# A change to a kernel

A Trainium2 kernel in raw Bass. Each change is traced through the code before it is run; then its result is given, and at the end why.

## The kernel

This version passes the check below. Parts that the changes do not touch are left out, as marked.

~~~python
from contextlib import ExitStack
import concourse.bass as bass
from concourse import mybir
F32 = mybir.dt.float32
F32R = mybir.dt.float32r
F16 = mybir.dt.float16
U8 = mybir.dt.uint8
ALU = mybir.AluOpType
ACT = mybir.ActivationFunctionType
AX_X = mybir.AxisListType.X
P = 128
EPS = 1e-5
# ... lines 13 to 15 left out
LEAST = -3.0e38
RANGE16 = 4096.0
def xattn_moe(nc, x, ctx_in, mask, g_x, b_x, g_l, b_l, wq, wkv, wout, g_o, b_o,
              centroids, expert_biases, ws_up, ws_down, w_up, w_down, out):
    B, S, D = x.shape
    T = B * S
    NT = T // P
    KEYS = 2 * S
    KT = KEYS // P
    QT = S // P
    DH = 64
    INNER = wq.shape[1]
    PAIRS = INNER // (2 * DH)
    SCALE = DH ** -0.5
# ... lines 30 to 36 stand in the diff
            return stack.enter_context(nc.semaphore(name))
        def lay(offset, specs):
            made = []
            for name, shape, dt in specs:
                size = 4 if dt in (F32, F32R) else 2 if dt == F16 else 1
                for n in shape[1:]:
                    size *= n
                made.append(nc.alloc_sbuf_tensor_at(name, shape, dt, offset=offset))
                offset += (size + 31) // 32 * 32
            return made, offset
        base = (nc.sbuf_base + 31) // 32 * 32
        (ident, one16, ident16, zeros16, cols, stats, mv, rs, shift, tmp, neg_max, p_sum, p_scaled, p_rinv,
         ), top = lay(base, [
            ("ident", [P, P], F32), ("one16", [P, P], F16), ("ident16", [P, P], F16), ("zeros16", [P, 512], F16),
            ("cols", [P, 4], F32), ("stats", [P, 2 * NT, 6], F32), ("mv", [P, 2 * NT, 2], F32),
# ... lines 52 to 71 stand in the diff
            ("wqT", [P, PAIRS, P], F32), ("wkT", [P, PAIRS, 2, P], F32),
        ])
        (sc, prob, p_hi, p_lo, probT, ao_hi, ao_lo), end2 = lay(step_base, [
            ("sc", [P, 2, KEYS], F32), ("prob", [P, TILES, KEYS], F32),
# ... lines 76 to 83 stand in the diff
            ("wo_s", [P, PAIRS, P], F32), ("mask_u8", [P, B, S], U8),
        ])
# ... lines 86 to 114 stand in the diff
        V_BANKS = (0, 1, 6, 7)
        CHUNKS = 2 * B * KT
# ... lines 117 to 125 left out
        s_late = sem("s_late")
        s_wup, s_wdn = sem("s_wup"), sem("s_wdn")
        s_mst, s_wst = sem("s_mst"), sem("s_wst")
        s_vst = [sem(f"s_vst{b}") for b in range(B)]
        s_pool = sem("s_pool")
        s_dve = sem("s_dve")
# ... lines 132 to 145 left out
        s_phi, s_plo, s_pT, s_pTsb = sem("s_phi"), sem("s_plo"), sem("s_pT"), sem("s_pTsb")
        s_av, s_aohi, s_aolo, s_wout = sem("s_av"), sem("s_aohi"), sem("s_aolo"), sem("s_wout")
# ... lines 148 to 157 stand in the diff
                                                   sem("s_shi"), sem("s_slo"), sem("s_sd"))
        s_wu, s_wd, s_pchain = sem("s_wu"), sem("s_wd"), sem("s_pchain")
# ... lines 160 to 170 stand in the diff
            def load_tokens(half):
                for b in (2 * half, 2 * half + 1):
# ... lines 173 to 181 left out
            sp.dma_start(mask_u8[:, :, :],
                         mask.rearrange("(o b) s -> o b s", o=1).broadcast_to([P, B, S])).then_inc(s_mask, 16)
# ... lines 184 to 189 left out
            def stage_v(pair, b):
                sp.dma_start(v_st[:, b, :, :], v_all[:, b * KT:(b + 1) * KT, bass.ds(pair * P, P)])\
                    .then_inc(s_vst[b], 16)
# ... lines 193 to 232 left out
        LATE = 16 * 7
        @block.gpsimd
        def _(pool):
# ... lines 236 to 245 left out
            pool.tensor_tensor(wv_lo[:, :], wkv_s[:, INNER:2 * INNER], wv_hi[:, :].bitcast(F32),
                               ALU.subtract).then_inc(s_wvlo, 1)
            pool.wait_ge(s_wohi, 1)
            pool.tensor_tensor(w_all[:, :, 5, :], wo_s[:, :, :], w_all[:, :, 4, :].bitcast(F32),
                               ALU.subtract).then_inc(s_wolo, 1)
# ... lines 251 to 254 left out
            def split_high(pr, step_in_pair, t, guard=True):
                if t % 2 == 0:
                    pool.wait_ge(s_rinv, pr * (2 * B) + (step_in_pair * 2 + t // 2 + 1))
                if guard:
                    pool.wait_ge(s_pT, pr * (B * TILES) + ((step_in_pair - 1) * TILES + t + 1))
                pool.tensor_tensor(p_hi[:, t, :], prob[:, t, :],
                                   p_rinv[:, t:t + 1].broadcast_to([P, KEYS]), ALU.mult).then_inc(s_phi, 1)
# ... lines 262 to 267 left out
            for b in range(B - 1):
                for t in range(TILES):
                    split_high(PAIRS - 1, b + 1, t)
# ... lines 271 to 278 stand in the diff
                pool.affine_select(out=sel16[:, :, :], in_=sel16[:, :, :], compare_op=ALU.not_equal,
                                   fill=1.0 / RANGE16, base=-part * E, pattern=[[-1, E], [0, FF]],
                                   channel_multiplier=1).then_inc(s_sel, 1)
# ... lines 282 to 288 stand in the diff
                pool.tensor_copy(hi, w[:, bass.ds(f * P, P)]).then_inc(s_pchain, 1)
                pool.wait_ge(s_pchain, n + 1)
                pool.sem_inc(s_held, 1)
                pool.tensor_tensor(lo, w[:, bass.ds(f * P, P)], hi.bitcast(F32), ALU.subtract)\
                    .then_inc(done, 1)
            def split_up(f, u, n, guard=True):
                if guard:
                    pool.wait_ge(s_u, f - 1)
                split(up_cols, wu_hi[:, u, :], wu_lo[:, u, :], f, n, s_wu)
            def split_down(f, u, n, guard=True):
# ... lines 299 to 317 stand in the diff
            act.dma_start(wq_s[:, :], wq).then_inc(s_wq, 16)
            act.dma_start(wkv_s[:, INNER:2 * INNER], wkv[:, INNER:2 * INNER]).then_inc(s_wv, 16)
# ... lines 320 to 324 left out
            def evac_wk(g):
                act.wait_ge(s_tp, g + 1)
                for head in range(2):
                    cut = slice(head * DH, (head + 1) * DH)
                    act.activation(wkT[cut, 4 * g:4 * g + 4, head, :],
                                   ps[cut, SCORE_BANK + g, :].rearrange("p (r c) -> p r c", r=4),
                                   ACT.Copy).then_inc(s_wT, 1)
            def evac_wq(g):
                act.wait_ge(s_tp, g + 3)
                act.activation(wqT[:, 4 * g:4 * g + 4, :],
                               ps[:, SCORE_BANK + 2 + g, :].rearrange("p (r c) -> p r c", r=4),
                               ACT.Copy).then_inc(s_wT, 1)
            def normalise_context(b):
                if b % 2 == 0:
                    act.wait_ge(s_shift, b // 2 + 1)
                for q in range(QT):
                    j = b // 2 * NT + 4 + b % 2 * QT + q
                    ins = act.activation(tok[:, b, q, :], tok[:, b, q, :], ACT.Identity,
# ... lines 343 to 380 left out
            def exp(k, t, guard=True):
# ... lines 382 to 384 left out
                act.activation(prob[:, t, :], sc[:, t % 2, :], ACT.Exp, bias=neg_max[:, t:t + 1],
                               scale=-1.0, accum_out=p_sum[:, t:t + 1]).then_inc(s_exp, 1)
            def evac_t(k, step, t):
# ... lines 388 to 391 left out
                act.activation(probT[:, head, :, qt * P:(qt + 1) * P],
                               ps[:, T_BANK + t % 2, :].rearrange("p (k c) -> p k c", k=KT),
                               ACT.Copy).then_inc(s_pTsb, 1)
            def ao_high(step):
                act.wait_ge(s_av, step + 2)
                act.wait_ge(s_wout, step + 1)
                act.activation(ao_hi[:, :], ps[:, AV_BANK, 0:S], ACT.Copy).then_inc(s_aohi, 1)
            def q_high(c, quarter, bank=Q_BANK):
                act.wait_ge(s_q, c + 1)
                head, half = quarter % 2, quarter // 2
                act.activation(q_hi[:, head, half * 512:(half + 1) * 512], ps[:, bank, :],
                               ACT.Copy).then_inc(s_qhi, 1)
            for what, n in OPENING:
# ... lines 405 to 407 left out
                        .then_inc(s_vact, 1)
                elif what == "q":
# ... lines 410 to 415 stand in the diff
                    k = pr * (B * TILES) + b * TILES
                    more = not (last and b == B - 1)
# ... lines 418 to 422 left out
                    if more:
                        exp(k + (2 * TILES - 1), TILES - 1)
# ... lines 425 to 481 stand in the diff
                skip = not (start and stop)
                pe.matmul(o, a_hi, b_hi, start=start, stop=False, skip_group_check=skip)
                pe.matmul(o, a_hi, b_lo, start=False, stop=False, skip_group_check=skip)
                return pe.matmul(o, a_lo, b_hi, start=False, stop=stop, skip_group_check=skip)
            pe.wait_ge(s_pool, 8)
            for g, (w, loaded) in enumerate(((wkv_s, s_wk), (wkv_s, s_wk), (wq_s, s_wq), (wq_s, s_wq))):
                pe.wait_ge(loaded, 16)
                for j in range(4):
                    r = 4 * (g % 2) + j
                    mm = pe.transpose(ps[:, SCORE_BANK + g, j * P:(j + 1) * P], w[:, r * P:(r + 1) * P],
                                      ident[:, :])
                mm.then_inc(s_tp, 1)
            def transpose_tokens(b):
# ... lines 495 to 498 left out
                for j in range(KT):
                    mm = pe.transpose(ps[:, AV_BANK + b % 2, j * P:(j + 1) * P], tok[:, b, j, :],
                                      ident[:, :])
                mm.then_inc(s_kvtp, 1)
# ... lines 503 to 553 left out
            for n in range(2):
                mm = pe.matmul(ps[:, OUT_BANK + n, :], zeros16[:, 0:P], zeros16[:, :], start=True, stop=True)
            mm.then_inc(s_wout, 1)
            pe.sem_inc(s_av, 1)
            def transpose_p(k, t):
                pe.wait_ge(s_plo, k + 1)
                pe.wait_ge(s_pTsb, k + 1)
                for j in range(KT):
                    cut = slice(j * P, (j + 1) * P)
                    o = ps[:, T_BANK + t % 2, cut]
                    pe.matmul(o, p_hi[:, t, cut], ident16[:, :], start=True, stop=False)
                    mm = pe.matmul(o, p_lo[:, t, cut], ident16[:, :], start=False, stop=True)
                mm.then_inc(s_pT, 1)
            def attend(pr, step, b):
                pe.wait_ge(s_pTsb, step * TILES + (TILES + 2))
                pe.wait_ge(s_vst[b], pr * 16 + 16)
                pe.wait_ge(s_aolo, step + 1)
                for j in range(KT):
                    for head in range(2):
                        cut = slice(head * DH, (head + 1) * DH)
                        mm = pe.matmul(ps[cut, AV_BANK, 0:S], v_st[:, b, j, cut], probT[:, head, j, :],
                                       start=(j == 0), stop=(j == KT - 1), skip_group_check=True)
                mm.then_inc(s_av, 1)
            def project(step, b):
                pe.wait_ge(s_aolo, step + 2)
# ... lines 579 to 584 stand in the diff
                    k = pr * (B * TILES) + b * TILES
                    more = not (last and b == B - 1)
                    for t in range(TILES):
                        transpose_p(k + t, t)
                        if t == 1 and not (first and b == 0):
# ... lines 590 to 595 stand in the diff
                                pe.wait_ge(s_qlo, pr * 4 + 6)
# ... lines 597 to 605 left out
            with pe.Fori(1, PAIRS - 1) as pr:
# ... lines 607 to 636 stand in the diff
                for half in range(2):
                    cut = slice(half * 512, (half + 1) * 512)
                    mm = three(ps[:, U_BANK + 2 * u + half, :], wu_hi[:, u, :], wu_lo[:, u, :],
                               xf_hi[:, cut], xf_lo[:, cut])
                mm.then_inc(s_u, 1)
            def spread(f, guard=True):
                if guard:
                    pe.wait_ge(s_h, f)
                w = sel16[:, :, :].rearrange("p e f -> p (e f)")[:, bass.ds(f * P, P)]
                for half in range(2):
# ... lines 647 to 673 stand in the diff
            mm.then_inc(s_cwt, 1)
            pe.wait_ge(s_sel, 3)
# ... lines 676 to 693 stand in the diff
                mm.then_inc(s_yt, 1)
        @block.vector
        def _(dve):
            count = [0]
            def chain(ins):
                ins.then_inc(s_dve, 1)
                count[0] += 1
            def chained():
                dve.wait_ge(s_dve, count[0])
            chain(dve.memset(mask_add[:, :, S:KEYS], 0.0))
            def inverse_std(w, done, at=0):
                r, v, t = rs[:, at:at + w], tmp[:, 0, at:at + w], tmp[:, 1, at:at + w]
                dve.wait_ge(*done)
                chain(dve.reciprocal(r, r))
                chained()
                chain(dve.tensor_tensor(t, r, r, ALU.mult))
                chained()
                chain(dve.tensor_tensor(t, t, v, ALU.mult))
                chained()
                chain(dve.tensor_scalar(t, t, -0.5, 1.5, ALU.mult, ALU.add))
                chained()
                chain(dve.tensor_tensor(r, r, t, ALU.mult))
                chained()
            def moments(tiles, at=0):
                for j, tile in enumerate(tiles, at):
                    chain(dve.bn_stats(stats[:, j, :], tile))
                chained()
                for j in range(at, at + len(tiles)):
                    chain(dve.bn_aggr(mv[:, j, :], stats[:, j, :]))
                chained()
            def normalise(o, tile, j):
                return dve.tensor_scalar(o, tile, mv[:, j, 0:1], rs[:, j:j + 1], ALU.subtract, ALU.mult)
# ... lines 726 to 795 left out
            def ao_low(step):
                dve.wait_ge(s_aohi, step + 1)
                dve.tensor_tensor(ao_lo[:, :], ps[:, AV_BANK, 0:S], ao_hi[:, :].bitcast(F32),
                                  ALU.subtract).then_inc(s_aolo, 1)
            def q_low(c, quarter, bank=Q_BANK):
                dve.wait_ge(s_qhi, c + 1)
                head, half = quarter % 2, quarter // 2
                cut = slice(half * 512, (half + 1) * 512)
                dve.tensor_tensor(q_lo[:, head, cut], ps[:, bank, :], q_hi[:, head, cut].bitcast(F32),
                                  ALU.subtract).then_inc(s_qlo, 1)
# ... lines 806 to 808 left out
            for what, n in OPENING:
                if what == "v" and n % 2:
                    dve.wait_ge(s_v, n + 1)
                    dve.tensor_copy(v_all[:, n // 2, 512:1024], ps[:, V_BANKS[n % 4], :]).then_inc(s_vdve, 1)
                elif what == "q":
                    q_low(n, n, T_BANK + n % 2)
                elif what == "s":
                    mask_scores(n, n, guard=n >= 2)
                elif what == "i":
# ... lines 818 to 823 stand in the diff
                    step = pr * B + b
# ... lines 825 to 831 left out
                    if more:
# ... lines 833 to 837 left out
                        invert(kk + 1, 2)
# ... lines 839 to 844 stand in the diff
            dve.sem_inc(s_aolo, 1)
# ... lines 846 to 907 stand in the diff
            chain(dve.tensor_scalar(w_sum[:, 0, :], w_sum[:, 0, :], COMBINE_EPS, 1.0 / RANGE16, ALU.add, ALU.mult))
# ... lines 909 to 914 left out
            chain(dve.tensor_copy(cw16[:, :, 0, :], combine[:, :, :]))
            chained()
# ... lines 917 to 934 stand in the diff
            h_low(0, 0)
            with dve.Fori(0, FT // 2 - 1) as i:
                weigh(i * 2 + 2, 0)
                h_low(i * 2 + 1, 1)
# ... lines 939 to 946 stand in the diff
                                  ps[:, 2 + half, :].rearrange("p (j d) -> p j d", j=4),
                                  x1[:, 4 * half:4 * half + 4, :], ALU.add).then_inc(s_y, 1)
# ... lines 949 to 969 left out
~~~

## The check

Each version is built for the chip and then run in the instruction-level simulator with its race detector on. The run must end, and the outputs must be finite and agree with the reference within bounds. A version can fail by a data race, a semaphore race, a deadlock, NaN or inf, wrong values, a read of memory that it has not written, or a refusal by the build. The simulator fills memory that was never written with NaN and refuses most reads of bytes that still belong to an earlier tile.

## Change 1, to the kernel above

~~~diff
--- before.py
+++ after.py
@@ -30,7 +30,8 @@
     E, _, FF = w_up.shape
     FT = E * FF // P
     TILES = 2 * QT
-    assert D == P and TILES == 4 and KEYS == 512
+    LEAD = 10
+    assert D == P and TILES == 4 and KEYS == 512 and NT == 8 and LEAD % 2 == 0
     stack = ExitStack()
     with stack:
         def sem(name):
@@ -52,20 +53,6 @@
             ("rs", [P, 2 * NT], F32), ("shift", [P, 2 * NT], F32), ("tmp", [P, 2, 2 * NT], F32),
             ("neg_max", [P, TILES], F32), ("p_sum", [P, TILES], F32), ("p_scaled", [P, TILES], F32), ("p_rinv", [P, TILES], F32),
         ])
-        late_base = top
-        (w_all, kv_hi, kv_lo, q_hi, q_lo), top = lay(top, [
-            ("w_all", [P, PAIRS, 6, P], F32R),
-            ("kv_hi", [P, B, KEYS], F32R), ("kv_lo", [P, B, KEYS], F32R),
-            ("q_hi", [P, 2, T], F32R), ("q_lo", [P, 2, T], F32R),
-        ])
-        late_end = top
-        (m_st, wo_st, v_st, mask_add), top = lay(top, [
-            ("m_st", [P, 4, P], F32R), ("wo_st", [P, 2, P], F32R),
-            ("v_st", [P, B, KT, P], F32), ("mask_add", [P, B, KEYS], F32),
-        ])
-        v_base = top
-        (v_all,), top = lay(top, [("v_all", [P, B * KT, INNER], F32)])
-        v_end = top
         step_base = top
         (tok, x_in, kvT, wqT, wkT), end1 = lay(step_base, [
             ("tok", [P, B, KT, P], F32), ("x_in", [P, NT, P], F32), ("kvT", [P, B, KEYS], F32),
@@ -76,8 +63,16 @@
             ("p_hi", [P, TILES, KEYS], F16), ("p_lo", [P, TILES, KEYS], F16),
             ("probT", [P, 2, KT, S], F32), ("ao_hi", [P, S], F32R), ("ao_lo", [P, S], F32R),
         ])
-        top = max(end1, end2)
-        raw_base = top
+        v_base = max(end1, end2)
+        (v_all, w_all, kv_hi, kv_lo, q_hi, q_lo, m_st, wo_st, v_st, mask_add), raw_base = lay(v_base, [
+            ("v_all", [P, B * KT, INNER], F32),
+            ("w_all", [P, PAIRS, 6, P], F32R),
+            ("kv_hi", [P, B, KEYS], F32R), ("kv_lo", [P, B, KEYS], F32R),
+            ("q_hi", [P, 2, T], F32R), ("q_lo", [P, 2, T], F32R),
+            ("m_st", [P, 4, P], F32R), ("wo_st", [P, 2, P], F32R),
+            ("v_st", [P, B, KT, P], F32), ("mask_add", [P, B, KEYS], F32),
+        ])
+        v_end = v_base + B * KT * INNER * 4
         (wq_s, wkv_s, wv_hi, wv_lo, wo_s, mask_u8), end1 = lay(raw_base, [
             ("wq_s", [P, INNER], F32), ("wkv_s", [P, 2 * INNER], F32),
             ("wv_hi", [P, INNER], F32R), ("wv_lo", [P, INNER], F32R),
@@ -86,29 +81,33 @@
         (wup_s, wdn_s), end2 = lay(raw_base, [
             ("wup_s", [P, E, FF], F32), ("wdn_s", [P, FT, P], F32),
         ])
-        assert max(end1, end2) <= nc.sbuf_usable_end, (max(end1, end2), nc.sbuf_usable_end)
-        (sel16, x_res, go_row, bo_row, bias_row, cent, centT, wsu, wsd, wsu_hi, wsu_lo, wsd_hi, wsd_lo,
-         outT, x1, xh, xfT, xf_hi, xf_lo, aff, biased, left, gate, combine, w_sum, top8, cw16, cwT16),\
-            end = lay(v_base, [
-                ("sel16", [P, E, FF], F16), ("x_res", [P, NT, P], F32), ("go_row", [P, P], F32),
-                ("bo_row", [P, P], F32), ("bias_row", [P, E], F32), ("cent", [E, P], F32),
-                ("centT", [P, E], F32), ("wsu", [P, FF], F32), ("wsd", [FF, P], F32),
-                ("wsu_hi", [P, FF], F32R), ("wsu_lo", [P, FF], F32R),
-                ("wsd_hi", [FF, P], F32R), ("wsd_lo", [FF, P], F32R),
-                ("outT", [P, T], F32), ("x1", [P, NT, P], F32), ("xh", [P, NT, P], F32),
-                ("xfT", [P, T], F32), ("xf_hi", [P, T], F32R), ("xf_lo", [P, T], F32R),
-                ("aff", [P, NT, E], F32), ("biased", [P, NT, E], F32), ("left", [P, NT, E], F32),
-                ("gate", [P, NT, E], F32), ("combine", [P, NT, E], F32), ("w_sum", [P, 2, NT], F32),
-                ("top8", [P, NT, 8], F32), ("cw16", [P, NT, 2, E], F16), ("cwT16", [P, T], F16),
-            ])
-        assert end <= v_end
-        (h, h_hi, h_lo, wu_hi, wu_lo, wd_hi, wd_lo, yT, y_out), end = lay(late_base, [
-            ("h", [P, 2, T], F32), ("h_hi", [P, 2, T], F32R), ("h_lo", [P, 2, T], F32R),
+        (x_res, go_row, bo_row, bias_row, cent, centT, wsu, wsd, wsd_hi, wsd_lo, w_sum, top8, x1, xf_hi,
+         xf_lo), h_base = lay(v_base, [
+            ("x_res", [P, NT, P], F32), ("go_row", [P, P], F32), ("bo_row", [P, P], F32),
+            ("bias_row", [P, E], F32), ("cent", [E, P], F32), ("centT", [P, E], F32),
+            ("wsu", [P, FF], F32), ("wsd", [FF, P], F32), ("wsd_hi", [FF, P], F32R), ("wsd_lo", [FF, P], F32R),
+            ("w_sum", [P, 2, NT], F32), ("top8", [P, NT, 8], F32), ("x1", [P, NT, P], F32),
+            ("xf_hi", [P, T], F32R), ("xf_lo", [P, T], F32R),
+        ])
+        (h,), h_end = lay(h_base, [("h", [P, FT, T], F32)])
+        over = -(-(h_end - raw_base) // (P * 4))
+        assert over <= FT - LEAD and h_base + T * 4 <= v_end
+        (outT,), _ = lay(h_base, [("outT", [P, T], F32)])
+        (yT, y_out), _ = lay(h_base, [("yT", [P, T], F32), ("y_out", [P, NT, P], F32)])
+        SCRATCH = 10
+        (xh, xfT, hs, biased, left, gate, combine, cw16), end3 = lay(h_base + (FT - SCRATCH) * T * 4, [
+            ("xh", [P, NT, P], F32), ("xfT", [P, T], F32), ("hs", [FF, T], F32),
+            ("biased", [P, NT, E], F32), ("left", [P, NT, E], F32),
+            ("gate", [P, NT, E], F32), ("combine", [P, NT, E], F32), ("cw16", [P, NT, 2, E], F16),
+        ])
+        assert SCRATCH <= FT - LEAD and end3 <= raw_base
+        (sel16, h_hi, h_lo, cwT16, wd_hi, wd_lo, wu_hi, wu_lo, wsu_hi, wsu_lo), end3 = lay(step_base, [
+            ("sel16", [P, E, FF], F16), ("h_hi", [P, 2, T], F32R), ("h_lo", [P, 2, T], F32R),
+            ("cwT16", [P, T], F16), ("wd_hi", [P, 2, P], F32R), ("wd_lo", [P, 2, P], F32R),
             ("wu_hi", [P, 2, P], F32R), ("wu_lo", [P, 2, P], F32R),
-            ("wd_hi", [P, 2, P], F32R), ("wd_lo", [P, 2, P], F32R),
-            ("yT", [P, T], F32), ("y_out", [P, NT, P], F32),
+            ("wsu_hi", [P, FF], F32R), ("wsu_lo", [P, FF], F32R),
         ])
-        assert end <= late_end
+        assert end3 <= v_base
         ps = stack.enter_context(nc.psum_tensor("ps", [P, 8, 512], F32))
         OUT_BANK, SCORE_BANK, T_BANK, AV_BANK, Q_BANK = 0, 2, 4, 6, 7
         U_BANK, CW_BANK, Y_BANK = 2, 6, 0
@@ -148,10 +147,10 @@
         s_q, s_qhi, s_qlo = sem("s_q"), sem("s_qhi"), sem("s_qlo")
         s_outT, s_outTt, s_d2 = sem("s_outT"), sem("s_outTt"), sem("s_d2")
         s_var2, s_std2 = sem("s_var2"), sem("s_std2")
+        s_biased = sem("s_biased")
         s_xh, s_xhT, s_xfT, s_xfhi, s_xflo = (sem("s_xh"), sem("s_xhT"), sem("s_xfT"), sem("s_xfhi"),
                                               sem("s_xflo"))
-        s_cent, s_centT, s_aff, s_affsb, s_eneg = (sem("s_cent"), sem("s_centT"), sem("s_aff"),
-                                                   sem("s_affsb"), sem("s_eneg"))
+        s_cent, s_centT, s_aff, s_sigmoid = sem("s_cent"), sem("s_centT"), sem("s_aff"), sem("s_sigmoid")
         s_xres = sem("s_xres")
         s_cw, s_cwt, s_cwT, s_sel = sem("s_cw"), sem("s_cwt"), sem("s_cwT"), sem("s_sel")
         s_sw, s_su, s_ssilu, s_shi, s_slo, s_sd = (sem("s_sw"), sem("s_su"), sem("s_ssilu"),
@@ -160,11 +159,13 @@
         s_u, s_cwb, s_silu, s_h, s_hhi, s_hlo, s_down = (sem("s_u"), sem("s_cwb"), sem("s_silu"),
                                                          sem("s_h"), sem("s_hhi"), sem("s_hlo"),
                                                          sem("s_down"))
-        s_yT, s_yt, s_y, s_out = sem("s_yT"), sem("s_yt"), sem("s_y"), sem("s_out")
+        s_last = sem("s_last")
+        s_yT, s_yt, s_y, s_out = [sem("s_yT0"), sem("s_yT1")], sem("s_yt"), sem("s_y"), sem("s_out")
         def row(v):
             return v.rearrange("(a d) -> a d", a=1)
         def col(v):
             return v.rearrange("(d a) -> d a", a=1)
+        h_all = h[:, :, :].rearrange("p f t -> p (f t)")
         block = stack.enter_context(nc.Block())
         @block.sync
         def _(sp):
@@ -271,8 +272,13 @@
             pool.wait_ge(s_late, LATE)
             pool.tensor_tensor(x_res[:, :, :], x_res[:, :, :],
                                bo_row[:, :].unsqueeze(1).broadcast_to([P, NT, P]), ALU.add).then_inc(s_xres, 1)
-            for b in range(B):
-                pool.wait_ge(s_vst[b], 16 * PAIRS)
+            pool.wait_ge(s_wout, PAIRS * B + 1)
+            pool.tensor_copy(wsu_hi[:, :], wsu[:, :]).then_inc(s_sw, 1)
+            pool.tensor_copy(wsd_hi[:, :], wsd[:, :]).then_inc(s_sw, 1)
+            pool.wait_ge(s_sw, 2)
+            pool.tensor_tensor(wsu_lo[:, :], wsu[:, :], wsu_hi[:, :].bitcast(F32), ALU.subtract).then_inc(s_sw, 1)
+            pool.tensor_tensor(wsd_lo[:, :], wsd[:, :], wsd_hi[:, :].bitcast(F32), ALU.subtract).then_inc(s_sw, 1)
+            pool.wait_ge(s_wout, PAIRS * B + 1)
             pool.memset(sel16[:, :, :], 0.0).then_inc(s_sel, 1)
             pool.wait_ge(s_sel, 1)
             for part in range(2):
@@ -282,7 +288,6 @@
                 pool.wait_ge(s_sel, part + 2)
             pool.wait_ge(s_wup, 16 * PAIRS)
             pool.wait_ge(s_wdn, 16 * PAIRS)
-            pool.wait_ge(s_wout, PAIRS * B + 1)
             up_cols = wup_s[:, :, :].rearrange("p e f -> p (e f)")
             down_cols = wdn_s[:, :, :].rearrange("p t d -> p (t d)")
             def split(w, hi, lo, f, n, done):
@@ -299,19 +304,18 @@
                 if guard:
                     pool.wait_ge(s_down, f - 1)
                 split(down_cols, wd_hi[:, u, :], wd_lo[:, u, :], f, n, s_wd)
-            split_up(0, 0, 0, guard=False)
-            split_up(1, 1, 1, guard=False)
-            split_up(2, 0, 2)
-            split_down(0, 0, 3, guard=False)
-            split_up(3, 1, 4)
-            split_down(1, 1, 5, guard=False)
-            with pool.Fori(1, FT // 2 - 1) as i:
-                split_up(i * 2 + 2, 0, i * 4 + 2)
-                split_down(i * 2, 0, i * 4 + 3)
-                split_up(i * 2 + 3, 1, i * 4 + 4)
-                split_down(i * 2 + 1, 1, i * 4 + 5)
-            split_down(FT - 2, 0, 2 * FT - 2)
-            split_down(FT - 1, 1, 2 * FT - 1)
+            for f in range(LEAD):
+                split_up(f, f % 2, f, guard=f >= 2)
+            for f in range(2):
+                split_up(f + LEAD, f % 2, LEAD + 2 * f)
+                split_down(f, f % 2, LEAD + 2 * f + 1, guard=False)
+            with pool.Fori(1, (FT - LEAD) // 2) as i:
+                for u in range(2):
+                    split_up(i * 2 + (u + LEAD), u, i * 4 + (LEAD + 2 * u))
+                    split_down(i * 2 + u, u, i * 4 + (LEAD + 2 * u + 1))
+            with pool.Fori((FT - LEAD) // 2, FT // 2) as i:
+                for u in range(2):
+                    split_down(i * 2 + u, u, i * 2 + (FT + u))
         @block.scalar
         def _(act):
             act.dma_start(wkv_s[:, 0:INNER], wkv[:, 0:INNER]).then_inc(s_wk, 16)
@@ -410,6 +414,13 @@
                     q_high(n, n, T_BANK + n % 2)
                 elif what == "x":
                     exp(n, n, guard=False)
+            def evac_out(half):
+                act.wait_ge(s_wout, PAIRS * B - 1 + 2 * half)
+                act.activation(outT[:, half * 512:(half + 1) * 512], ps[:, OUT_BANK + half, :], ACT.Copy)\
+                    .then_inc(s_outT, 1)
+            def root2(n):
+                act.wait_ge(s_var2, n + 1)
+                act.activation(rs[:, 4 * n:4 * n + 4], tmp[:, 0, 4 * n:4 * n + 4], ACT.Sqrt).then_inc(s_std2, 1)
             def pair_body(pr, last):
                 for b in range(B):
                     step = pr * B + b
@@ -425,57 +436,65 @@
                     if not last:
                         q_high(pr * 4 + (4 + b), b)
                     ao_high(step)
+                    if last and b == B - 2:
+                        evac_out(0)
+                    if last and b == B - 1:
+                        root2(0)
             act.sem_inc(s_pTsb, 2)
             with act.Fori(0, PAIRS - 1) as pr:
                 pair_body(pr, False)
             pair_body(PAIRS - 1, True)
-            act.wait_ge(s_wout, PAIRS * B + 1)
-            act.activation(outT[:, 512:1024], ps[:, OUT_BANK + 1, :], ACT.Copy).then_inc(s_outT, 1)
-            for n in range(2):
-                act.wait_ge(s_var2, n + 1)
-                act.activation(rs[:, 0:NT], tmp[:, 0, 0:NT], ACT.Sqrt).then_inc(s_std2, 1)
-            for half in range(2):
+            evac_out(1)
+            root2(1)
+            root2(2)
+            def evac_xf(half):
                 act.wait_ge(s_xhT, half + 1)
                 act.activation(xfT[:, half * 512:(half + 1) * 512], ps[:, 4 + half, :], ACT.Copy)\
                     .then_inc(s_xfT, 1)
-            for half in range(2):
+            def xf_high(half):
                 act.wait_ge(s_xfT, half + 1)
                 act.activation(xf_hi[:, half * 512:(half + 1) * 512], xfT[:, half * 512:(half + 1) * 512],
                                ACT.Copy).then_inc(s_xfhi, 1)
-            act.wait_ge(s_affsb, 1)
-            act.activation(gate[:, :, :], aff[:, :, :], ACT.Exp, scale=-1.0).then_inc(s_eneg, 1)
+            evac_xf(0)
+            root2(3)
+            xf_high(0)
+            evac_xf(1)
+            xf_high(1)
+            act.wait_ge(s_biased, 2)
+            act.activation(gate[:, :, :].rearrange("p (a j) e -> p a (j e)", a=2), ps[:, 6:8, 0:4 * E],
+                           ACT.Sigmoid).then_inc(s_sigmoid, 1)
             act.wait_ge(s_su, 1)
-            act.activation(h[0:FF, 0, :].rearrange("p (a c) -> p a c", a=2), ps[0:FF, U_BANK:U_BANK + 2, :],
+            act.activation(hs[:, :].rearrange("p (a c) -> p a c", a=2), ps[0:FF, U_BANK + 2:U_BANK + 4, :],
                            ACT.Silu).then_inc(s_ssilu, 1)
-            act.wait_ge(s_ssilu, 1)
-            act.activation(h_hi[0:FF, 0, :], h[0:FF, 0, :], ACT.Copy).then_inc(s_shi, 1)
-            def silu(f, u, guard=True):
+            def silu(f, u):
                 act.wait_ge(s_u, f + 1)
-                if guard:
-                    act.wait_ge(s_hlo, f - 1)
-                act.activation(h[:, u, :].rearrange("p (a c) -> p a c", a=2),
+                act.activation(h_all[:, bass.ds(f * T, T)].rearrange("p (a c) -> p a c", a=2),
                                ps[:, U_BANK + 2 * u:U_BANK + 2 * u + 2, :], ACT.Silu).then_inc(s_silu, 1)
             def h_high(f, u, guard=True):
                 act.wait_ge(s_h, f + 1)
                 if guard:
                     act.wait_ge(s_down, f - 1)
-                act.activation(h_hi[:, u, :], h[:, u, :], ACT.Copy).then_inc(s_hhi, 1)
+                act.activation(h_hi[:, u, :], h_all[:, bass.ds(f * T, T)], ACT.Copy).then_inc(s_hhi, 1)
+            silu(0, 0)
+            act.wait_ge(s_ssilu, 1)
+            act.activation(h_hi[0:FF, 0, :], hs[:, :], ACT.Copy).then_inc(s_shi, 1)
+            for f in range(1, LEAD):
+                silu(f, f % 2)
             act.wait_ge(s_sd, 1)
-            silu(0, 0, guard=False)
-            silu(1, 1, guard=False)
             h_high(0, 0, guard=False)
-            silu(2, 0)
+            silu(LEAD, 0)
             h_high(1, 1, guard=False)
-            with act.Fori(0, FT // 2 - 2) as i:
-                silu(i * 2 + 3, 1)
+            with act.Fori(0, (FT - LEAD) // 2 - 1) as i:
+                silu(i * 2 + (LEAD + 1), 1)
                 h_high(i * 2 + 2, 0)
-                silu(i * 2 + 4, 0)
+                silu(i * 2 + (LEAD + 2), 0)
                 h_high(i * 2 + 3, 1)
             silu(FT - 1, 1)
-            h_high(FT - 2, 0)
-            h_high(FT - 1, 1)
-            act.wait_ge(s_down, FT)
-            act.activation(yT[:, 512:1024], ps[:, Y_BANK + 1, :], ACT.Copy).then_inc(s_yT, 1)
+            with act.Fori((FT - LEAD) // 2, FT // 2) as i:
+                h_high(i * 2, 0)
+                h_high(i * 2 + 1, 1)
+            act.wait_ge(s_last, 2)
+            act.activation(yT[:, 512:1024], ps[:, Y_BANK + 1, :], ACT.Copy).then_inc(s_yT[1], 1)
         @block.tensor
         def _(pe):
             def three(o, a_hi, a_lo, b_hi, b_lo, start=True, stop=True):
@@ -579,6 +598,12 @@
                 at = b * S
                 three(ps[:, OUT_BANK + at // 512, at % 512:at % 512 + S], wo_st[:, 0, :], wo_st[:, 1, :],
                       ao_hi[:, :], ao_lo[:, :], start=False, stop=False).then_inc(s_wout, 1)
+            def turn_out(half, bank):
+                pe.wait_ge(s_outT, half + 1)
+                for j in range(4):
+                    at = (4 * half + j) * P
+                    mm = pe.transpose(ps[:, bank, j * P:(j + 1) * P], outT[:, at:at + P], ident[:, :])
+                mm.then_inc(s_outTt, 1)
             def pair_body(pr, first, last):
                 for b in range(B):
                     step = pr * B + b
@@ -590,6 +615,8 @@
                             if b == 1:
                                 pe.wait_ge(s_wst, pr * 16 + 16)
                             project(step - 1, (b - 1) % B)
+                            if last and b == B - 1:
+                                turn_out(0, Q_BANK)
                         if more:
                             pe.wait_ge(s_masked, k + (TILES + t - 1))
                             if t == 0 and b == B - 1:
@@ -607,30 +634,29 @@
                 pair_body(pr, False, False)
             pair_body(PAIRS - 1, False, True)
             project(PAIRS * B - 1, B - 1)
-            for g in range(2):
-                pe.wait_ge(s_outT, 2)
+            pe.wait_ge(s_late, LATE)
+            pe.transpose(ps[:, AV_BANK, 0:E], cent[:, :], ident[0:E, 0:E]).then_inc(s_cent, 1)
+            turn_out(1, SCORE_BANK)
+            def affinities(half):
+                pe.wait_ge(s_xh, half + 1)
                 for j in range(4):
-                    mm = pe.transpose(ps[:, 2 + g, j * P:(j + 1) * P],
-                                      outT[:, (4 * g + j) * P:(4 * g + j + 1) * P], ident[:, :])
-                mm.then_inc(s_outTt, 1)
-            pe.wait_ge(s_late, LATE)
-            pe.transpose(ps[:, 6, 0:E], cent[:, :], ident[0:E, 0:E]).then_inc(s_cent, 1)
-            pe.wait_ge(s_xh, 1)
-            for g in range(2):
+                    mm = pe.transpose(ps[:, 4 + half, j * P:(j + 1) * P], xh[:, 4 * half + j, :], ident[:, :])
+                mm.then_inc(s_xhT, 1)
+                if half == 0:
+                    pe.wait_ge(s_centT, 1)
+                pe.wait_ge(s_xfT, half + 1)
                 for j in range(4):
-                    mm = pe.transpose(ps[:, 4 + g, j * P:(j + 1) * P], xh[:, 4 * g + j, :], ident[:, :])
-                mm.then_inc(s_xhT, 1)
-            pe.wait_ge(s_centT, 1)
-            pe.wait_ge(s_xfT, 2)
-            for j in range(NT):
-                mm = pe.matmul(ps[:, 7, j * E:(j + 1) * E], xfT[:, j * P:(j + 1) * P], centT[:, :],
-                               start=True, stop=True)
-            mm.then_inc(s_aff, 1)
+                    at = (4 * half + j) * P
+                    mm = pe.matmul(ps[:, 6 + half, j * E:(j + 1) * E], xfT[:, at:at + P], centT[:, :],
+                                   start=True, stop=True)
+                mm.then_inc(s_aff, 1)
+            affinities(0)
+            affinities(1)
             pe.wait_ge(s_xflo, 2)
             pe.wait_ge(s_sw, 4)
             for half in range(2):
                 cut = slice(half * 512, (half + 1) * 512)
-                mm = three(ps[0:FF, U_BANK + half, :], wsu_hi[:, :], wsu_lo[:, :], xf_hi[:, cut], xf_lo[:, cut])
+                mm = three(ps[0:FF, U_BANK + 2 + half, :], wsu_hi[:, :], wsu_lo[:, :], xf_hi[:, cut], xf_lo[:, cut])
             mm.then_inc(s_su, 1)
             def up(f, u):
                 pe.wait_ge(s_wu, f + 1)
@@ -647,27 +673,35 @@
                     mm = pe.matmul(ps[:, CW_BANK + half, :], w, cwT16[:, half * 512:(half + 1) * 512],
                                    start=True, stop=True)
                 mm.then_inc(s_cwb, 1)
-            def down(f, u):
+            def down(f, u, done=(None, s_down)):
                 pe.wait_ge(s_hlo, f + 1)
                 pe.wait_ge(s_wd, f + 1)
                 for half in range(2):
                     cut = slice(half * 512, (half + 1) * 512)
                     mm = three(ps[:, Y_BANK + half, :], wd_hi[:, u, :], wd_lo[:, u, :],
                                h_hi[:, u, cut], h_lo[:, u, cut], start=False, stop=False)
-                mm.then_inc(s_down, 1)
-            pe.wait_ge(s_slo, 1)
-            for half in range(2):
-                cut = slice(half * 512, (half + 1) * 512)
-                o = ps[:, Y_BANK + half, :]
-                pe.matmul(o, wsd_hi[:, :], h_hi[0:FF, 0, cut], start=True, stop=False, skip_group_check=True)
-                pe.matmul(o, wsd_hi[:, :], h_lo[0:FF, 0, cut], start=False, stop=False, skip_group_check=True)
-                mm = pe.matmul(o, wsd_lo[:, :], h_hi[0:FF, 0, cut], start=False, stop=False,
-                               skip_group_check=True)
-            mm.then_inc(s_sd, 1)
+                    if done[half] is not None:
+                        mm.then_inc(done[half], 1)
             up(0, 0)
+            pe.wait_ge(s_ssilu, 1)
             up(1, 1)
+            for f in range(2, LEAD):
+                pe.wait_ge(s_silu, f - 1)
+                up(f, f % 2)
+                if f == 4:
+                    pe.wait_ge(s_slo, 1)
+                    for half in range(2):
+                        cut = slice(half * 512, (half + 1) * 512)
+                        o = ps[:, Y_BANK + half, :]
+                        pe.matmul(o, wsd_hi[:, :], h_hi[0:FF, 0, cut], start=True, stop=False,
+                                  skip_group_check=True)
+                        pe.matmul(o, wsd_hi[:, :], h_lo[0:FF, 0, cut], start=False, stop=False,
+                                  skip_group_check=True)
+                        mm = pe.matmul(o, wsd_lo[:, :], h_hi[0:FF, 0, cut], start=False, stop=False,
+                                       skip_group_check=True)
+                    mm.then_inc(s_sd, 1)
             pe.wait_ge(s_cw, 1)
-            pe.wait_ge(s_affsb, 1)
+            pe.wait_ge(s_sigmoid, 1)
             t16 = ps[:, CW_BANK, :].bitcast(F16)
             for j in range(NT):
                 mm = pe.transpose(t16[:, j * P:(j + 1) * P], cw16[:, j, :, :].rearrange("p a e -> p (a e)"), one16[:, :])
@@ -676,18 +710,22 @@
             pe.wait_ge(s_cwT, 1)
             spread(0, guard=False)
             spread(1)
-            def slot(f, u):
-                pe.wait_ge(s_silu, f + 1)
-                up(f + 2, u)
-                spread(f + 2)
-                down(f, u)
-            with pe.Fori(0, FT // 2 - 1) as i:
-                slot(i * 2, 0)
-                slot(i * 2 + 1, 1)
+            with pe.Fori(0, (FT - LEAD) // 2) as i:
+                for u in range(2):
+                    f = i * 2 + u
+                    pe.wait_ge(s_silu, f + (LEAD - 1))
+                    up(f + LEAD, u)
+                    spread(f + 2)
+                    down(f, u)
+            with pe.Fori((FT - LEAD) // 2, FT // 2 - 1) as i:
+                for u in range(2):
+                    f = i * 2 + u
+                    spread(f + 2)
+                    down(f, u)
             down(FT - 2, 0)
-            down(FT - 1, 1)
-            pe.wait_ge(s_yT, 2)
+            down(FT - 1, 1, (s_last, s_last))
             for g in range(2):
+                pe.wait_ge(s_yT[g], 1)
                 for j in range(4):
                     mm = pe.transpose(ps[:, 2 + g, j * P:(j + 1) * P],
                                       yT[:, (4 * g + j) * P:(4 * g + j + 1) * P], ident[:, :])
@@ -818,6 +856,37 @@
                     invert(n // 2, n)
                 elif what == "lo":
                     split_low(n, n)
+            turned = [[ps[:, bank, j * P:(j + 1) * P] for j in range(4)] for bank in (Q_BANK, SCORE_BANK)]
+            def variances(n):
+                half = n % 2
+                if n < 2:
+                    dve.wait_ge(s_outTt, half + 1)
+                    moments(turned[half], 4 * n)
+                else:
+                    moments([x1[:, 4 * half + j, :] for j in range(4)], 4 * n)
+                dve.tensor_scalar(tmp[:, 0, 4 * n:4 * n + 4], mv[:, 4 * n:4 * n + 4, 1], EPS, None, ALU.add)\
+                   .then_inc(s_var2, 1)
+            def residual(half):
+                inverse_std(4, (s_std2, half + 1), 4 * half)
+                for j in range(4):
+                    chain(dve.scalar_tensor_tensor(out=x1[:, 4 * half + j, :], in0=turned[half][j],
+                                                   scalar=mv[:, 4 * half + j, 0:1],
+                                                   in1=go_row[:, :], op0=ALU.subtract, op1=ALU.mult))
+                dve.wait_ge(s_xres, 1)
+                chained()
+                for j in range(4):
+                    chain(dve.scalar_tensor_tensor(out=x1[:, 4 * half + j, :], in0=x1[:, 4 * half + j, :],
+                                                   scalar=rs[:, 4 * half + j:4 * half + j + 1],
+                                                   in1=x_res[:, 4 * half + j, :], op0=ALU.mult, op1=ALU.add))
+                chained()
+            def expert_input(half):
+                n = 2 + half
+                inverse_std(4, (s_std2, n + 1), 4 * n)
+                for j in range(4):
+                    ins = normalise(xh[:, 4 * half + j, :], x1[:, 4 * half + j, :], 4 * n + j)
+                    if j < 3:
+                        chain(ins)
+                ins.then_inc(s_xh, 1)
             def pair_body(pr, last):
                 nonlocal mask_now
                 for b in range(B):
@@ -839,6 +908,8 @@
                         split_low(k + 1, 1)
                     if not last:
                         q_low(pr * 4 + (4 + b), b)
+                    if last and b == B - 1:
+                        variances(0)
                     ao_low(step)
                     if more:
                         split_low(k + 2, 2)
@@ -846,62 +917,41 @@
             with dve.Fori(0, PAIRS - 1) as pr:
                 pair_body(pr, False)
             pair_body(PAIRS - 1, True)
-            dve.wait_ge(s_wout, PAIRS * B + 1)
-            dve.tensor_copy(outT[:, 0:512], ps[:, OUT_BANK, :]).then_inc(s_outT, 1)
-            dve.wait_ge(s_late, LATE)
-            dve.tensor_copy(wsu_hi[:, :], wsu[:, :]).then_inc(s_sw, 1)
-            dve.tensor_copy(wsd_hi[:, :], wsd[:, :]).then_inc(s_sw, 1)
-            dve.wait_ge(s_sw, 2)
-            dve.tensor_tensor(wsu_lo[:, :], wsu[:, :], wsu_hi[:, :].bitcast(F32), ALU.subtract).then_inc(s_sw, 1)
-            dve.tensor_tensor(wsd_lo[:, :], wsd[:, :], wsd_hi[:, :].bitcast(F32), ALU.subtract).then_inc(s_sw, 1)
-            turned = [ps[:, 2 + j // 4, j % 4 * P:(j % 4 + 1) * P] for j in range(NT)]
-            dve.wait_ge(s_outTt, 2)
-            moments(turned)
-            dve.tensor_scalar(tmp[:, 0, 0:NT], mv[:, 0:NT, 1], EPS, None, ALU.add).then_inc(s_var2, 1)
-            inverse_std(NT, (s_std2, 1))
-            for j in range(NT):
-                chain(dve.scalar_tensor_tensor(out=x1[:, j, :], in0=turned[j], scalar=mv[:, j, 0:1],
-                                               in1=go_row[:, :], op0=ALU.subtract, op1=ALU.mult))
-            dve.wait_ge(s_xres, 1)
-            chained()
-            for j in range(NT):
-                chain(dve.scalar_tensor_tensor(out=x1[:, j, :], in0=x1[:, j, :], scalar=rs[:, j:j + 1],
-                                               in1=x_res[:, j, :], op0=ALU.mult, op1=ALU.add))
-            chained()
-            moments([x1[:, j, :] for j in range(NT)])
-            dve.tensor_scalar(tmp[:, 0, 0:NT], mv[:, 0:NT, 1], EPS, None, ALU.add).then_inc(s_var2, 1)
-            inverse_std(NT, (s_std2, 2))
-            for j in range(NT):
-                ins = normalise(xh[:, j, :], x1[:, j, :], j)
-                if j < NT - 1:
-                    chain(ins)
-            ins.then_inc(s_xh, 1)
+            residual(0)
+            variances(1)
+            variances(2)
             dve.wait_ge(s_cent, 1)
-            dve.tensor_copy(centT[:, :], ps[:, 6, 0:E]).then_inc(s_centT, 1)
-            for half in range(2):
+            dve.tensor_copy(centT[:, :], ps[:, AV_BANK, 0:E]).then_inc(s_centT, 1)
+            residual(1)
+            expert_input(0)
+            variances(3)
+            expert_input(1)
+            def take(half):
+                rows = slice(4 * half, 4 * half + 4)
+                dve.wait_ge(s_xfhi, half + 1)
                 cut = slice(half * 512, (half + 1) * 512)
-                dve.wait_ge(s_xfhi, half + 1)
                 dve.tensor_tensor(xf_lo[:, cut], xfT[:, cut], xf_hi[:, cut].bitcast(F32), ALU.subtract)\
                    .then_inc(s_xflo, 1)
-            dve.wait_ge(s_aff, 1)
-            dve.tensor_copy(aff[:, :, :], ps[:, 7, :].rearrange("p (j e) -> p j e", j=NT)).then_inc(s_affsb, 1)
-            dve.wait_ge(s_affsb, 1)
-            chain(dve.tensor_tensor(biased[:, :, :], aff[:, :, :],
-                                    bias_row[:, :].unsqueeze(1).broadcast_to([P, NT, E]), ALU.add))
+                dve.wait_ge(s_aff, half + 1)
+                dve.tensor_tensor(biased[:, rows, :],
+                                  ps[:, 6 + half, 0:4 * E].rearrange("p (j e) -> p j e", j=4),
+                                  bias_row[:, :].unsqueeze(1).broadcast_to([P, 4, E]), ALU.add)\
+                   .then_inc(s_biased, 1)
+            def find(half):
+                for j in range(4 * half, 4 * half + 4):
+                    chain(dve.max(top8[:, j, :], biased[:, j, :]))
+                chained()
+                for j in range(4 * half, 4 * half + 4):
+                    chain(dve.match_replace(left[:, j, :], top8[:, j, :], biased[:, j, :], LEAST))
+            take(0)
+            take(1)
+            dve.wait_ge(s_biased, 2)
+            find(0)
+            find(1)
             chained()
-            for j in range(NT):
-                chain(dve.max(top8[:, j, :], biased[:, j, :]))
-            chained()
-            for j in range(NT):
-                chain(dve.match_replace(left[:, j, :], top8[:, j, :], biased[:, j, :], LEAST))
-            chained()
-            chain(dve.tensor_tensor(biased[:, :, :], left[:, :, :], biased[:, :, :], ALU.not_equal))
-            dve.wait_ge(s_eneg, 1)
-            chain(dve.tensor_scalar(gate[:, :, :], gate[:, :, :], 1.0, None, ALU.add))
-            chained()
-            chain(dve.reciprocal(gate[:, :, :], gate[:, :, :]))
-            chained()
-            chain(dve.tensor_tensor(gate[:, :, :], gate[:, :, :], biased[:, :, :], ALU.mult))
+            dve.wait_ge(s_sigmoid, 1)
+            chain(dve.scalar_tensor_tensor(out=gate[:, :, :], in0=left[:, :, :], scalar=LEAST,
+                                           in1=gate[:, :, :], op0=ALU.is_equal, op1=ALU.mult))
             chained()
             chain(dve.tensor_reduce(w_sum[:, 0, :], gate[:, :, :], AX_X, ALU.add))
             chained()
@@ -917,18 +967,18 @@
             dve.tensor_tensor(cw16[:, :, 1, :], combine[:, :, :], cw16[:, :, 0, :], ALU.subtract)\
                .then_inc(s_cw, 1)
             dve.wait_ge(s_shi, 1)
-            dve.tensor_tensor(h_lo[0:FF, 0, :], h[0:FF, 0, :], h_hi[0:FF, 0, :].bitcast(F32), ALU.subtract)\
+            dve.tensor_tensor(h_lo[0:FF, 0, :], hs[:, :], h_hi[0:FF, 0, :].bitcast(F32), ALU.subtract)\
                .then_inc(s_slo, 1)
             dve.wait_ge(s_cwt, 1)
             dve.tensor_copy(cwT16[:, :], ps[:, CW_BANK, :].bitcast(F16)).then_inc(s_cwT, 1)
             def weigh(f, u):
                 dve.wait_ge(s_silu, f + 1)
                 dve.wait_ge(s_cwb, f + 1)
-                hv = h[:, u, :].rearrange("p (a c) -> p a c", a=2)
+                hv = h_all[:, bass.ds(f * T, T)].rearrange("p (a c) -> p a c", a=2)
                 dve.tensor_tensor(hv, hv, ps[:, CW_BANK:CW_BANK + 2, :], ALU.mult).then_inc(s_h, 1)
             def h_low(f, u):
                 dve.wait_ge(s_hhi, f + 1)
-                dve.tensor_tensor(h_lo[:, u, :], h[:, u, :], h_hi[:, u, :].bitcast(F32), ALU.subtract)\
+                dve.tensor_tensor(h_lo[:, u, :], h_all[:, bass.ds(f * T, T)], h_hi[:, u, :].bitcast(F32), ALU.subtract)\
                    .then_inc(s_hlo, 1)
             weigh(0, 0)
             weigh(1, 1)
@@ -939,8 +989,8 @@
                 weigh(i * 2 + 3, 1)
                 h_low(i * 2 + 2, 0)
             h_low(FT - 1, 1)
-            dve.wait_ge(s_down, FT)
-            dve.tensor_copy(yT[:, 0:512], ps[:, Y_BANK, :]).then_inc(s_yT, 1)
+            dve.wait_ge(s_last, 1)
+            dve.tensor_copy(yT[:, 0:512], ps[:, Y_BANK, :]).then_inc(s_yT[0], 1)
             for half in range(2):
                 dve.wait_ge(s_yt, half + 1)
                 dve.tensor_tensor(y_out[:, 4 * half:4 * half + 4, :],
~~~

### Trace

1. Diff order.
- LEAD=10 and new asserts.
- Layout: w_all, kv_*, q_*, staging and mask_add move behind v_all. The late buffers are relaid, h becomes [P, FT, T], scratch sits in h slots FT-10 and up, and sel16/h_hi/w?_hi/wsu_* go to step_base.
- Semaphores s_biased, s_sigmoid, s_last and the s_yT pair are added; s_affsb and s_eneg go.
- Pool: wsu/wsd splits move here, the s_vst waits go, and the split schedule is new.
- Act: evac_out, root2, evac_xf, xf_high, Sigmoid, and a silu lead.
- PE: turn_out in banks 7 and 2, affinities in banks 6 and 7, shared up in banks 4-5, and up running LEAD ahead.
- DVE: variances/residual/expert_input by halves, and a new router chain. `dve.wait_ge(s_late, LATE)` is removed.

2. Shapes. KEYS=512 gives S=256, KT=4, QT=2; NT=8 gives T=1024, B=4. The slices up to 512:1024 and eight transposes give INNER=1024, PAIRS=8. `ps[:, 7, :]` split over NT gives E=64. FF is not printed. FF=64 (FT=32) is taken: FF=128 needs 64 KiB for wup_s and wdn_s alone and cannot fit, while FF=32 would fail `SCRATCH <= FT - LEAD`. The input dimensions are left out.

3. Space. From v_base: v_all 65536, w_all 24576, kv 16384, q 16384, m_st 2048, wo_st 1024, v_st 8192, mask_add 8192 give raw_base = v_base+142336. Before v_base stand about 2976 bytes of constants and 32768 of the step region. wup_s and wdn_s add 32768: 2976+32768+142336+32768 = 210848 plus the builder's base, against 212992. The same buffers are summed before and after, only reordered, and all these sizes are multiples of 32. The end is therefore unchanged and the base assertion of the earlier layout covered it.

4. New overlay. x_res through xf_lo take 4096+512+512+256+512+256+256+512+512+512+64+256+4096+4096+4096 = 20544 bytes. h ends at 151616, which is 9280 past raw_base, so over = ceil(9280/512) = 19 <= 22. Scratch starts at 20544+22*4096 = 110656 and ends at 133184 <= 142336. The step_base overlay holds 8192+8192+8192+2048+4*1024+2*256 = 31232 <= 32768. All assertions hold.

5. Does h overwrite unread wup_s? Slot 29 crosses 121792 by 1088 bytes (columns 0-2); slot 31 reaches column 18. silu(29) waits s_u >= 30, and up(29) waited s_wu >= 30, so columns 0-29 are already split. wdn_s starts 16384 past raw_base, beyond reach.

6. Is outT written over v_all too early? It covers 20544..24640, rows 5 and 6 of v_all, which belong to b=1. evac_out(0) waits s_wout >= 31, which is the opening increment plus projects 0..29. PE ran attend(29) before project(29), and attend waited s_vst[1] >= 128. The last staging read of those rows has landed. evac_out(0) reads bank 0 while project(30) writes bank 1, so banks stay apart.

7. Can the last pair deadlock? PE at b=3, t=1 runs project(30), needing s_aolo 32 from ao_low(30), then turn_out(0), needing s_outT 1. Act gives that after ao_high(30), behind s_wout 31. DVE reaches variances(0) only at b=3, and root2(0) follows ao_high(31). No cycle appears. Bank 7 was last read by q_low(31), whose result the batch-2 scores need; the exact PE wait is in left-out lines.

8. DVE residual(0), instruction by instruction. inverse_std(4, (s_std2, 1), 0) waits for root2(0). Then four operations use `in1=go_row[:, :]`. Only after them stands `dve.wait_ge(s_xres, 1)`. Who writes go_row, and what orders the write first? It is one of the late loads counted by s_late (x_res, go_row, bo_row, bias_row, cent, wsu, wsd make 16*7); their issuing lines are left out. The former DVE code waited `dve.wait_ge(s_late, LATE)` before its first go_row read, and that line is gone.

9. Could another engine carry the order? Before those reads DVE has seen s_outTt >= 1 from turn_out(0), which PE issues inside the last pair. `pe.wait_ge(s_late, LATE)` comes only after project(31), followed by cent and turn_out(1). s_std2 >= 1 comes from act's root2(0), which waited s_var2 1, itself DVE's own variances(0). The previous waits s_aohi, s_av and s_wout come from attention. Pool waits s_late, but its signal s_xres is consumed after the four reads. Per the Trainium skill's DMA page, only the full completion count says the data has landed. No printed line puts the go_row DMA before its first DVE read.

10. Are the other late reads covered? bo_row and x_res: pool after s_late. cent: PE after s_late. wsu and wsd: pool after s_late, then s_wout 33. bias_row: take() follows s_xres. Only go_row is exposed; for half 1 the earlier s_xres already covers it.

11. Router. affinities(0) writes bank 6 after s_centT; affinities(1) writes bank 7 after s_xh 2, past DVE's turned[0] reads. The Sigmoid reads banks 6 and 7 after s_biased 2, and PE's cw transposes wait s_sigmoid. match_replace writes LEAST and is_equal compares with LEAST, so the mask selects the top eight. Shared up uses banks 4-5 after s_xflo 2, which follows both evac_xf reads; up(1,1) waits s_ssilu.

12. Expert loops. Pool chain indices: 0..9, 10..13, then 14 at i=1, 53 at i=10, 54 at i=11, ending at 63. PE: i=0 runs up(10), spread(2), down(0); i=10 runs up(31), the last one; the second loop ends with spread(31) and down(29), then come down(30) and down(31). Act: silu(10), silu 11..30 with h_high 2..21, silu(31), h_high 22..31. silu(12) needs slot 2's up, after down(1), whose h_high(1) is earlier. up(f) waits silu(f-2). s_last rises from PE in order, bank 0 first. Scratch slot 22 is overwritten by silu(22), after up(22), hence after cwT. These all close.

13. Weighing. The single open access is the go_row read in residual(0) against its load. It exists on every schedule as an unordered pair, though the data may usually land in time. An unseen DVE wait could cover it; none is printed. The forecast is a data race between that DMA write and the DVE read.

Verdict before the run: it fails with a data race (chance of passing: 24 in 100).

### Result

The version failed with a data race.

~~~text
RaceCondition: Single-core race (core 0)
READ(go_row_94) without proper synchronization with prior op WRITE(go_row_94) that updates s_late to 32, but this READ only waited on s_late >= 0. The prior op is SDMA packets on HWDGE queue of SP (qSPDynamicHW) engines 0,1,2,3,4,5,6,7,8,9,10,11,12,13,14,15 (#78 on engine 0).
Prior Instruction I-263 :  SP DMACopy out=[dt.float32@go_row_94_set:[[128, 128], [1, 128]]] in=[dt.float32@in_L0_xattn_g_o_set:[[0, 128], [1, 128]]] queue=qSPDynamicHW mode=Copy oob_is_err=True cce_op=AluOpType.bypass single_packet=False ant_dge_precooked=True  update:S[s_late]+=16
Current Instruction I-3186 : DVE TensorScalarPtr wait:S[s_dve]>=62 out=[dt.float32@x1_105_set:[[1024, 128], [1, 128]]] in=[dt.float32@ps_set+3584:[[4096, 128], [1, 128]], dt.float32@mv_55_set:[[32, 128], [1, 1]], dt.float32@go_row_94_set:[[128, 128], [1, 128]]] op0=AluOpType.subtract reverse0=False op1=AluOpType.mult reverse1=False apply_transpose=False is_tensor_scalar_addr=False is_scalar_tensor_tensor=True is_tensor_tensor_scan=False negate_second_output=False  update:S[s_dve]++1
~~~

## Trying a fix

Step 8 found this fault: I-3186 is the first `go_row` read in `residual(0)`, with s_late at 0, against DMA I-263, which brings s_late to 32. DVE needs the full `LATE` count, placed in `residual` directly before the reads, because earlier completions can be mixed.

~~~diff
--- before.py
+++ after.py
@@ -869,4 +869,5 @@
             def residual(half):
                 inverse_std(4, (s_std2, half + 1), 4 * half)
+                dve.wait_ge(s_late, LATE)
                 for j in range(4):
                     chain(dve.scalar_tensor_tensor(out=x1[:, 4 * half + j, :], in0=turned[half][j],
~~~

The wait orders every late load before the `go_row` reads of both halves. It stands after DVE's last `ao_low`, so attention and project(31) need nothing behind it, and a deadlock would need a left-out SP wait on later DVE work, which is unlikely. No space or count changes. The remaining risk is a second fault hidden by the first, in the router, the overlays or the two expert loops. Chance of passing: 83 in 100.

The patched version passed the check.

The pass confirms that the added `dve.wait_ge(s_late, LATE)` orders the `go_row` reads and closes no deadlock, though the patched version was not run on a chip. It cures the fault and keeps the change whole. The first four operations now also wait for late loads that they do not read, but on the shared `s_late` nothing less than the full count proves that `go_row` has landed. Moving `dve.wait_ge(s_xres, 1)` above those operations should order them too, since Pool raises `s_xres` after its own `s_late` wait; that was not run. The message does not say that `s_late` stood at 0, as the try put it: it says that the read had waited only for `s_late >= 0`, which is no wait. That no left-out SP wait stood in the way was a guess, now borne out.

## Why change 1 failed

The deciding rule is that a DMA must be proved complete before an engine reads what it wrote, here by a wait for its completion increment, directly or through another engine. The Trainium skill's DMA page says that only the full count means the data has landed. Before the change, the DVE's own wait stood before the wsu/wsd splits and protected the `go_row` reads as well.

A chip has no other order here either. If the load is late, the read takes old bytes of `v_all`, since `go_row` overlays it, and x1 is wrong. How often that would happen was not run.

The trace in hindsight. The forecast was right, by the true cause. Steps 8 and 9 decided it, and both hold.

The layout sums recount: 142336, 20544, 151616, 133184, 31232, and 210848 before the base. Step 2 inferred E and FF, step 7 left a PE wait on bank 7 to unseen lines, and step 8 inferred the seven loads. The message's `s_late >= 0` settles step 13's doubt about an unseen DVE wait. The patched version passes with step 10's remaining reads, the overlays and the loops of step 12 unchanged, so the check found no second fault there.

To carry over. When work moves from one engine to another, list every wait that leaves with it, and check which later reads on the old engine relied on that wait, such as a DMA-loaded row read before any signal that carries the load's completion.
